# Splitting the tensor engine's per-slot projection matmuls into two halves, interleaved with the state transposes

A Trainium2 kernel in raw Bass, reviewed for correctness before it was run.

## The reference

~~~python
import numpy as np
import jax
import jax.numpy as jnp
def _softmax(x, axis=-1):
    return jax.nn.softmax(x, axis=axis)
def _gelu(x):
    return jax.nn.gelu(x, approximate=True)
def _silu(x):
    return jax.nn.silu(x)
def _sigmoid(x):
    return jax.nn.sigmoid(x)
def _layernorm(x, axis=-1, eps=1e-05):
    m = jnp.mean(x, axis=axis, keepdims=True)
    v = jnp.var(x, axis=axis, keepdims=True)
    return (x - m) / jnp.sqrt(v + eps)
def _scatter_add(tgt, idx, src, axis=0):
    return tgt.at[idx].add(src)
def _segment_sum(src, seg, n):
    return jax.ops.segment_sum(src, seg, n)
kernel_name = 'mk_recurrent_d1_jaxref_r8_84aeb4'
def setup_inputs(seed: int=0):
    np.random.seed(seed)
    _w = jnp.asarray
    def _L0_attn_setup():
        import jax, jax.numpy as jnp
        import numpy as np
        H = 512
        D = 1024
        N = 16
        K = 4
        R = 32
        BATCH = 1
        L = 256
        EPS = 1e-06
        def _rmsnorm(x, w):
            return x * jax.lax.rsqrt(jnp.mean(x * x, axis=-1, keepdims=True) + EPS) * w
        key = jax.random.key(seed)
        ks = jax.random.split(key, 10)
        s = 0.02
        return {'hidden_states': jax.random.normal(ks[0], (BATCH, L, H), jnp.float32), 'W_in': jax.random.normal(ks[1], (2 * D, H), jnp.float32) * s, 'conv_w': jax.random.normal(ks[2], (D, K), jnp.float32) * s, 'conv_b': jax.random.normal(ks[3], (D,), jnp.float32) * s, 'Wx': jax.random.normal(ks[4], (R + 2 * N, D), jnp.float32) * s, 'dt_ln_w': jnp.ones((R,), jnp.float32), 'b_ln_w': jnp.ones((N,), jnp.float32), 'c_ln_w': jnp.ones((N,), jnp.float32), 'Wdt': jax.random.normal(ks[5], (D, R), jnp.float32) * s, 'dt_bias': jax.random.normal(ks[6], (D,), jnp.float32) * s, 'A': -jnp.exp(jax.random.normal(ks[7], (D, N), jnp.float32) * 0.5), 'D_param': jnp.ones((D,), jnp.float32), 'W_out': jax.random.normal(ks[8], (H, D), jnp.float32) * s}
    _L0_attn_in = _L0_attn_setup()
    def _L0_ffn_setup():
        import jax, jax.numpy as jnp
        import numpy as np
        HIDDEN = 512
        INTER = 1376
        key = jax.random.key(seed)
        k0, k1, k2, k3 = jax.random.split(key, 4)
        scale_h = 1.0 / np.sqrt(HIDDEN)
        scale_i = 1.0 / np.sqrt(INTER)
        return {'x': jax.random.normal(k0, (4, 32, HIDDEN), dtype=jnp.float32), 'w_gate': jax.random.normal(k1, (INTER, HIDDEN), dtype=jnp.float32) * scale_h, 'w_up': jax.random.normal(k2, (INTER, HIDDEN), dtype=jnp.float32) * scale_h, 'w_down': jax.random.normal(k3, (HIDDEN, INTER), dtype=jnp.float32) * scale_i}
    _L0_ffn_in = _L0_ffn_setup()
    _d = {'L0_attn_hidden_states': _L0_attn_in['hidden_states'], 'L0_attn_W_in': _L0_attn_in['W_in'], 'L0_attn_conv_w': _L0_attn_in['conv_w'], 'L0_attn_conv_b': _L0_attn_in['conv_b'], 'L0_attn_Wx': _L0_attn_in['Wx'], 'L0_attn_dt_ln_w': _L0_attn_in['dt_ln_w'], 'L0_attn_b_ln_w': _L0_attn_in['b_ln_w'], 'L0_attn_c_ln_w': _L0_attn_in['c_ln_w'], 'L0_attn_Wdt': _L0_attn_in['Wdt'], 'L0_attn_dt_bias': _L0_attn_in['dt_bias'], 'L0_attn_A': _L0_attn_in['A'], 'L0_attn_D_param': _L0_attn_in['D_param'], 'L0_attn_W_out': _L0_attn_in['W_out'], 'L0_ffn_w_gate': _L0_ffn_in['w_gate'], 'L0_ffn_w_up': _L0_ffn_in['w_up'], 'L0_ffn_w_down': _L0_ffn_in['w_down']}
    _x0 = _d['L0_attn_hidden_states']
    _d['L0_attn_hidden_states'] = jax.random.normal(jax.random.fold_in(jax.random.key(seed), 1), (4, 512, 512), dtype=_x0.dtype)
    del _x0
    return _d
def reference(L0_attn_hidden_states, L0_attn_W_in, L0_attn_conv_w, L0_attn_conv_b, L0_attn_Wx, L0_attn_dt_ln_w, L0_attn_b_ln_w, L0_attn_c_ln_w, L0_attn_Wdt, L0_attn_dt_bias, L0_attn_A, L0_attn_D_param, L0_attn_W_out, L0_ffn_w_gate, L0_ffn_w_up, L0_ffn_w_down):
    def _L0_attn_ref(hidden_states, W_in, conv_w, conv_b, Wx, dt_ln_w, b_ln_w, c_ln_w, Wdt, dt_bias, A, D_param, W_out):
        import jax, jax.numpy as jnp
        import numpy as np
        H = 512
        D = 1024
        N = 16
        K = 4
        R = 32
        BATCH = 1
        L = 256
        EPS = 1e-06
        def _rmsnorm(x, w):
            return x * jax.lax.rsqrt(jnp.mean(x * x, axis=-1, keepdims=True) + EPS) * w
        proj = hidden_states @ W_in.T
        u, gate = jnp.split(proj, 2, axis=-1)
        x = jnp.transpose(u, (0, 2, 1))
        x = jax.lax.conv_general_dilated(x, conv_w[:, None, :], window_strides=(1,), padding=[(K - 1, 0)], dimension_numbers=('NCH', 'OIH', 'NCH'), feature_group_count=D)
        u = jax.nn.silu(jnp.transpose(x, (0, 2, 1)) + conv_b)
        ssm_p = u @ Wx.T
        dt, Bm, Cm = jnp.split(ssm_p, [R, R + N], axis=-1)
        dt = _rmsnorm(dt, dt_ln_w)
        Bm = _rmsnorm(Bm, b_ln_w)
        Cm = _rmsnorm(Cm, c_ln_w)
        delta = jax.nn.softplus(dt @ Wdt.T + dt_bias)
        def step(state, xs):
            d_t, B_t, C_t, u_t = xs
            dA = jnp.exp(d_t[..., None] * A)
            state = dA * state + (d_t * u_t)[..., None] * B_t[:, None, :]
            y_t = jnp.einsum('bdn,bn->bd', state, C_t)
            return (state, y_t)
        init = jnp.zeros((hidden_states.shape[0], D, N), hidden_states.dtype)
        xs = (jnp.swapaxes(delta, 0, 1), jnp.swapaxes(Bm, 0, 1), jnp.swapaxes(Cm, 0, 1), jnp.swapaxes(u, 0, 1))
        _, ys = jax.lax.scan(step, init, xs)
        y = jnp.swapaxes(ys, 0, 1) + u * D_param
        y = y * jax.nn.silu(gate)
        return y @ W_out.T
    def _L0_ffn_ref(x, w_gate, w_up, w_down):
        import jax, jax.numpy as jnp
        import numpy as np
        HIDDEN = 512
        INTER = 1376
        gate = jax.nn.silu(jnp.einsum('bsh,ih->bsi', x, w_gate))
        up = jnp.einsum('bsh,ih->bsi', x, w_up)
        return jnp.einsum('bsi,hi->bsh', gate * up, w_down)
    x = L0_attn_hidden_states
    xn = _layernorm(x, axis=-1)
    s = _L0_attn_ref(xn, L0_attn_W_in, L0_attn_conv_w, L0_attn_conv_b, L0_attn_Wx, L0_attn_dt_ln_w, L0_attn_b_ln_w, L0_attn_c_ln_w, L0_attn_Wdt, L0_attn_dt_bias, L0_attn_A, L0_attn_D_param, L0_attn_W_out)
    g = _silu(_L0_ffn_ref(xn, L0_ffn_w_gate, L0_ffn_w_up, L0_ffn_w_down))
    x = x + s * g
    return x
_drawn_inputs = setup_inputs
def setup_inputs(seed=0):
    import zlib
    import numpy as np
    out = dict(_drawn_inputs(seed))
    spreads = {'L0_attn_dt_ln_w': (1.0, 0.2),
     'L0_attn_b_ln_w': (1.0, 0.2),
     'L0_attn_c_ln_w': (1.0, 0.2),
     'L0_attn_D_param': (1.0, 0.2)}
    factors = {}
    for name, (base, spread) in spreads.items():
        noise = np.random.default_rng([zlib.crc32(name.encode()), seed]).standard_normal(out[name].shape)
        drawn = base * np.exp(spread * noise) if base else spread * noise
        out[name] = jnp.asarray(drawn.astype(out[name].dtype))
    for name, factor in factors.items():
        out[name] = (out[name] * factor).astype(out[name].dtype)
    return out
~~~

## The kernel before

This version passed the check below.

Parts that the change does not touch are left out, as marked.

~~~python
import numpy as np
import concourse.bass as bass
from concourse import mybir
from concourse.alu_op_type import AluOpType as ALU
from contextlib import ExitStack
NB, T, H, D, N, R, KC, I = 4, 512, 512, 1024, 16, 32, 4, 1376
P = 128
KH, KD, KI, TC = H // P, D // P, -(-I // P), T // P
HF = 2
JH = KD // HF
UNITS = N * HF
SLOTS = 2 * UNITS
SCANS = UNITS * JH
PAIRS = KD // 2
F = R + 2 * N
G = R + 1
FN = F + 1
LN_EPS, RMS_EPS = 1e-5, 1e-6
Z_MAX = 88.0
W_RING, HI_RING, B_RING, U_RING, H_BANKS = 2, 2, 2, 3, 2
FFN0, GATE1, OUT0, U0, DOWN0, GATE0 = 0, 11, 13, 17, 21, 27
ENTRIES = 29
TAIL_DOWN, TAIL_OUT = 29, 35
FIRST = [U0, U0 + 1, U0 + 2, U0 + 3, GATE0, GATE0 + 1]
RING_FIRST = list(range(OUT0)) + [U0, DOWN0, U0 + 1] + list(range(DOWN0 + 1, GATE0))
RING_MID = list(range(OUT0, U0)) + list(range(DOWN0, GATE0))
LAST = list(range(OUT0, U0)) + 2 * [TAIL_DOWN + d for d in range(6)] + [TAIL_OUT + o for o in range(4)]
N_SPLIT, N_MADE = 19, 15
LEAD = 4
Q_FFN, Q_GATE1, Q_XT = 0, 22, 26
S_OUT = 23
GATE0_AT = (45, 46, 49, 50)
U_AT = (31, 32, 34, 35, 37, 38, 40, 41)
DOWN_AT = {33: (0, range(0, 4)), 36: (0, range(4, 8)), 39: (0, range(8, 11)),
# ... lines 35 to 37 left out
DOWN_BANK, DOWN_SILU = (1, 1, 0, 1), {43: 0, 48: 1, 58: 2, 62: 3}
U_BANK, GATE0_BANK = (2, 0), (2, 0, 1, 2)
SSM_AT = {47: (0, 1), 48: (2, 3)}
S_YB1, S_Z1, S_OT, S_YB0, S_SQ, S_DTT, S_Z0 = 1, 5, 32, 36, 52, 53, 54
S_TAIL_DOWN, S_TAIL_OUT = (33, 41), 50
# ... lines 43 to 51 left out
ORDINAL = {job[0]: o for o, job in enumerate(split_order(True))}
MADE = [(o, job[0], job[1]) for o, job in enumerate(split_order(True)) if o < N_MADE]
HI_AT = {q + 1: (o, k) for o, k, q in MADE}
LO_AT = {q + 2: (o, k) for o, k, q in MADE}
def handed_over(u):
    return (0, 2) if 11 <= u < 23 else () if u in (29, 30) else (0,)
OFF = [(u, c) for u in range(UNITS) for c in handed_over(u)]
OFF_ADDS = [(u, c) for u, c in OFF if u % N > 0]
ON = [(u, c) for u in range(UNITS) for c in range(TC) if (u, c) not in OFF]
# ... lines 61 to 95 left out
def build(nc, x, w_ring, w_x, w_dt, conv_w, conv_b, a_par, d_par, ln_w, ident_d, out):
    fp32 = mybir.dt.float32
    fp32r = mybir.dt.float32r
    ACT = mybir.ActivationFunctionType
    AX = mybir.AxisListType
    ctx = ExitStack()
    with ctx:
        def sb(name, shape, dtype=fp32):
            return ctx.enter_context(nc.sbuf_tensor("sb_" + name, shape, dtype))
        def ps(name):
            return ctx.enter_context(nc.psum_tensor(name, [P, T], fp32))
        def sem(name):
            return ctx.enter_context(nc.semaphore(name))
# ... lines 109 to 139 left out
        S = sb("S", [P, KI, T])
# ... lines 141 to 152 left out
        w_cache = nc.dram_tensor("w_cache", [N_SPLIT, P, 2, 2, H], fp32, kind="Internal").ap()
        b_dram = [nc.dram_tensor(f"b_rows{q}", [N, T], fp32, kind="Internal").ap() for q in range(HF)]
# ... lines 155 to 229 left out
        N_CONST = 16 * (len(consts) + 1)
# ... lines 231 to 261 left out
        def _(sp):
# ... lines 263 to 266 left out
            def row(m):
                sp.dma_start(bb[:, m % B_RING, :], b_dram[m % UNITS // N][m % N, :].partition_broadcast(P)).then_inc(b_in[m % B_RING], 16)
            def keep(o, buf):
                sp.dma_start(w_cache[o], w_sp[:, buf].bitcast(fp32)).then_inc(wc_out[buf], 16)
            for t in range(TC):
                sp.dma_start(xio[:, t, :], x[0, t * P:(t + 1) * P, :]).then_inc(x0_in[t], 16)
# ... lines 273 to 283 left out
            def sequence(b, first, last):
# ... lines 285 to 303 left out
                def from_cache(o):
                    c = b + 1 if o < 2 else b
                    if o < 2:
                        sp.wait_ge(gt_ps, c * KD + 4 - 2 * o)
                    elif o < GATE1 + 2:
                        sp.wait_ge(fu_ps, b * KI + o - 1)
                    elif o < GATE1 + 4:
                        sp.wait_ge(gt_ps, b * KD + JH + 2 * (o - GATE1 - 2) + 2)
                    else:
                        if first:
                            for r in range(HI_RING):
                                sp.wait_ge(wc_out[r], 16 * (2 + len(range(r, min(o - 1, N_MADE), 2))))
                        sp.wait_ge(u_ps, (b + 1) * KD + 2 * (o - GATE1 - 4) + 2)
                    sp.dma_start(w_sp[:, o % HI_RING].bitcast(fp32), w_cache[o]).then_inc(wl_in[o % HI_RING], 16)
                for what, k, after in load_order(first, last):
                    if after == "x_last":
                        sp.wait_ge(out_dma, b * 16)
                    if what == "row":
                        sp.wait_ge(dBu_done, b * SLOTS + 2 * k + 2)
                        row(k + B_RING)
                    elif what == "used":
# ... lines 325 to 346 left out
        def _(act):
# ... lines 348 to 357 left out
            def ln_apply(c, t):
                if t == 0:
                    act.wait_ge(ln_rstd, 2 * c + 2)
                nc.scalar.activation(xio[:, t, :], xio[:, t, :], ACT.Identity, bias=rstd[:, 2, t:t + 1],
                                     scale=rstd[:, 1, t:t + 1]).then_inc(xn_done, 1)
            def round_w(slot, buf):
                nc.scalar.copy(w_hi[:, buf], ring[:, slot]).then_inc(hi_done, 1)
            def round_first(p):
                act.wait_ge(w_in[p % W_RING], 16 * (p // W_RING + 1))
                if p >= HI_RING:
                    act.wait_ge(u_ps, 2 * (p - HI_RING + 1))
                if p >= 2 * HI_RING:
                    act.wait_ge(wc_out[p % HI_RING], 16)
                round_w(p % W_RING, p % HI_RING)
            def round_entry(b, o, k):
                act.wait_ge(w_in[slot_of(b, k)], loaded(b, k))
                act.wait_ge(wc_out[o % HI_RING], 16 * (2 + o // 2))
                if o < 2:
                    act.wait_ge(gt_ps, b * KD + JH)
                elif o < GATE1 + 2:
                    act.wait_ge(fu_ps, b * KI + o - 1)
                elif o < GATE1 + 4:
                    act.wait_ge(gt_ps, b * KD + JH + 2 * (o - GATE1 - 2) + 2)
                else:
                    act.wait_ge(u_ps, (b + 1) * KD + 2 * (o - GATE1 - 4) + 2)
                round_w(slot_of(b, k), o % HI_RING)
            def first_tap(c, j, bank):
                act.wait_ge(u_ps, c * KD + j + 1)
                if not (isinstance(c, int) and c == 0):
                    act.wait_ge(v_done, c * PAIRS)
# ... lines 388 to 433 left out
            def gate_tanh(c, j, bank):
                act.wait_ge(gt_ps, c * KD + j + 1)
                nc.scalar.activation(sgate[:, j, :], bank[:, :], ACT.Tanh, scale=0.5).then_inc(gtt_done, 1)
            for t in range(TC):
# ... lines 438 to 468 left out
            def sequence(b, first, last):
# ... lines 470 to 481 left out
                def side(s):
# ... lines 483 to 485 left out
                    if s % 2 == 0 and 0 <= t < KI:
                        act.wait_ge(fg_ps, b * KI + t + 1)
                        if t == 0 and not first:
                            act.wait_ge(dn_ps, b * 3 * KH)
                        nc.scalar.activation(S[:, t, :], pj[2 * t % 3][:, :], ACT.Tanh, scale=0.5).then_inc(fth_done, 1)
                    j = s - S_Z1 - 3 + JH
                    if JH <= j < KD:
                        if j == JH and not first:
                            act.wait_ge(dBu_done, b * SLOTS)
                        softplus_exp(b, j, pj[3])
                    if s == S_Z1 + 7:
# ... lines 497 to 567 left out
                for s in range(SLOTS):
                    decay(s)
                    side(s)
                    for i, c in OFF:
                        if s == 2 * i + 2 + c // 2:
                            take_state(b, i, c, first)
                        elif s == 2 * i + 2 + c // 2 - SLOTS and not first:
                            take_state(b - 1, i, c, False)
                    if s == 1 and not first:
# ... lines 577 to 582 left out
        def _(pool):
            pool.wait_ge(init_done, 2)
            def power_ln(c):
                pool.wait_ge(ln_var, c + 1)
                nc.gpsimd.tensor_tensor(rstd[:, 1, :], rstd[:, 0, :], half[:, 0:TC], ALU.pow).then_inc(ln_rstd, 1)
                pool.wait_ge(ln_rstd, 2 * c + 1)
                nc.gpsimd.tensor_tensor(rstd[:, 2, :], mv[:, 0, :], rstd[:, 1, :], ALU.mult).then_inc(ln_rstd, 1)
            def power_rms(c):
                pool.wait_ge(mse_done, (c + 1) * 2)
                nc.gpsimd.tensor_tensor(ms[:, 2].rearrange("p c g -> p (c g)"), ms[:, 1].rearrange("p c g -> p (c g)"),
                                        half[:, :], ALU.pow).then_inc(rms_done, 1)
            def rest_w(slot, buf, count):
                pool.wait_ge(hi_done, count)
                nc.gpsimd.tensor_tensor(w_lo[:, buf], ring[:, slot], w_hi[:, buf].bitcast(fp32),
                                        ALU.subtract).then_inc(lo_done, 1)
            def conv_silu(c, j):
# ... lines 599 to 611 left out
            def add_part(c_b, i, c):
# ... lines 613 to 615 left out
                if (i - 1, c) in ON:
                    pool.wait_ge(y_done, c_b * len(ON) + done_by(ON, i - 1, c))
                elif before:
                    pool.wait_ge(yp_done, c_b * len(OFF_ADDS) + before[-1] + 1)
                y = yT[:, c, hf * JH * P:(hf + 1) * JH * P]
                nc.gpsimd.tensor_tensor(y, y, part[:, q % 2, :], ALU.add).then_inc(yp_done, 1)
            power_ln(0)
            for p in range(HI_RING):
# ... lines 624 to 631 left out
            def sequence(b, first, last):
                for s in range(SLOTS):
                    i, hf = s // 2, s // UNITS
                    j = hf * JH + 2 * (s % 2)
                    if s == UNITS - 12:
                        pool.wait_ge(b_out[1], (b + 1) * 16)
                    if s == SLOTS - 4 and not last:
                        pool.wait_ge(b_out[0], (b + 2) * 16)
                        if not first:
# ... lines 641 to 655 left out
                    for m, c in OFF_ADDS:
                        if s == 2 * m + 4 + c // 2:
                            add_part(b, m, c)
                        elif s == 2 * m + 4 + c // 2 - SLOTS and not first:
                            add_part(b - 1, m, c)
                    j = s - S_YB1 - 7 + JH
# ... lines 662 to 680 left out
                    if s == S_DTT + 1:
                        power_rms(b + 1)
                    if s >= SLOTS - 2:
                        step_size(b + 1, s - SLOTS + 2)
                        inputs(b + 1, s - SLOTS + 2)
            sequences(pool, sequence)
            for m, c in OFF_ADDS:
                if SLOTS <= 2 * m + 4 and m < UNITS - 1:
                    add_part(NB - 1, m, c)
            for j in range(JH, KD):
                times_gate(NB - 1, j)
        @block.vector
        def _(dve):
            nc.vector.memset(half[:, :], -0.5).then_inc(init_done, 1)
            nc.vector.memset(nrm[:, :, R:G], 1.0).then_inc(init_done, 1)
            xT_bank = [pj[2], pj[3], pj[2], pj[3]]
            def ln_stats(c, t):
                if isinstance(c, int) and c == 0:
                    dve.wait_ge(x0_in[t], 16)
                elif t == 0:
                    dve.wait_ge(x_in, c * 16)
                nc.vector.bn_stats(stats[:, t, :], xio[:, t, :]).then_inc(ln_stat, 1)
            def ln_variance(c):
# ... lines 704 to 707 left out
                dve.wait_ge(ln_aggr, c * 6 + 3)
                nc.vector.tensor_scalar(mv[:, 0, :], mv[:, 0, :], -0.5, None, ALU.mult).then_inc(ln_aggr, 1)
                nc.vector.tensor_tensor(mv[:, 1, :], mv[:, 1, :], mv[:, 1, :], ALU.mult).then_inc(ln_aggr, 1)
                nc.vector.tensor_scalar(mv[:, 2, :], mv[:, 2, :], 1.0 / H, LN_EPS, ALU.mult, ALU.add).then_inc(ln_aggr, 1)
# ... lines 712 to 760 left out
            dve.wait_ge(const_in, N_CONST)
            nc.vector.tensor_scalar(cw[:, :, :], cw[:, :, :], 0.5, None, ALU.mult).then_inc(half_done, 1)
            nc.vector.tensor_scalar(cb[:, :], cb[:, :], 0.5, None, ALU.mult).then_inc(half_done, 1)
            for k in range(KH):
                rest_x(0, k, pj[k])
# ... lines 766 to 780 left out
            def sequence(b, first, last):
                def add_state(c_b, i, c):
# ... lines 783 to 786 left out
                    if n == 0:
                        dve.wait_ge(cs_done, c_b + 1)
                        nc.vector.tensor_scalar(y, hT[c % H_BANKS][:, :], cn, None, ALU.mult).then_inc(y_done, 1)
                    else:
                        if (i - 1, c) in ON:
# ... lines 792 to 794 left out
                        nc.vector.scalar_tensor_tensor(out=y, in0=hT[c % H_BANKS][:, :], scalar=cn, in1=y,
                                                       op0=ALU.mult, op1=ALU.add).then_inc(y_done, 1)
                q_ffn, q_gate1, q_xt = [q + shift(first) for q in (Q_FFN, Q_GATE1, Q_XT)]
                def side(s):
                    if first and 1 <= s < 3:
# ... lines 800 to 804 left out
                    if JH <= j < KD and not first:
                        add_ud(b - 1, j, pj[3])
                    t = (s - q_ffn - 4) // 2
                    if 0 <= t < KI and s % 2 == 0:
                        dve.wait_ge(fth_done, b * KI + t + 1)
                        nc.vector.scalar_tensor_tensor(out=S[:, t, :], in0=S[:, t, :], scalar=1.0, in1=pj[2 * t % 3][:, :],
                                                       op0=ALU.add, op1=ALU.mult).then_inc(fs_done, 1)
                    if 0 <= t < KI and s % 2 == 1:
                        dve.wait_ge(fu_ps, b * KI + t + 1)
                        dve.wait_ge(fs_done, b * KI + t + 1)
                        nc.vector.scalar_tensor_tensor(out=S[:, t, :], in0=S[:, t, :], scalar=0.5, in1=pj[(2 * t + 1) % 3][:, :],
# ... lines 816 to 826 left out
                    if JH <= j < KD:
                        gate_silu(b, j, pj[(Q_GATE1 + j - JH) % 3])
                    e = (s - S_OUT - 4) // 2
                    if (s - S_OUT) % 2 == 0 and 0 <= e < KH and not first:
# ... lines 831 to 848 left out
                    if s - 4 in U_AT:
                        j = U_AT.index(s - 4)
                        taps(b + 1, j, pj[U_BANK[j % 2]])
                    if s == S_SQ:
                        rms_squares(b + 1)
                        weigh(slice(0, TC), pj[3][:, 0:TC * F].rearrange("p (c f) -> p c f", f=F))
                    if s - 4 in GATE0_AT:
                        gate_silu(b + 1, GATE0_AT.index(s - 4), pj[GATE0_BANK[GATE0_AT.index(s - 4)]])
                    if s in DOWN_SILU:
                        ffn_silu(b, DOWN_SILU[s], pj[DOWN_BANK[DOWN_SILU[s]]])
                for s in range(SLOTS):
                    i, part = s // 2, s % 2
                    dve.wait_ge(dBu_done, b * SLOTS + s + 1)
                    for e in range(2):
                        g = 2 * s + e
                        dve.wait_ge(dA_done, b * SCANS + g + 1)
                        nc.vector.tensor_tensor_scan(h[:, i % 2, 2 * part + e, :], dA[g % 2][:, :], dBu[:, dbu_buffer(s), e, :],
                                                     0.0, ALU.mult, ALU.add).then_inc(scan_done, 1)
                    for c in (2 * part, 2 * part + 1):
                        if i > 0 and (i - 1, c) in ON:
                            add_state(b, i - 1, c)
                        elif i == 0 and not first and (UNITS - 1, c) in ON:
                            add_state(b - 1, UNITS - 1, c)
                    side(s)
# ... lines 873 to 887 left out
                dve.wait_ge(last_ps, c + 1)
                scale_g(c, pj[c])
                if c == 0:
                    dve.wait_ge(xr_in, NB * 16)
                dve.wait_ge(og_done, b * TC + c + 1)
                nc.vector.tensor_tensor(xio[:, c, :], gT[:, c, :], xio[:, c, :], ALU.add).then_inc(o_done, 1)
        @block.tensor
        def _(pe):
            def transpose_x(c, k, bank):
                if k == 0:
                    pe.wait_ge(xn_done, (c + 1) * TC)
                for t in range(TC):
                    done = nc.tensor.transpose(bank[:, t * P:(t + 1) * P], xio[:, t, k * P:(k + 1) * P], ident[:, :])
                done.then_inc(xT_ps, 1)
            def first_from_x(bank):
                hi, lo = w_hi[:, 0, 0], w_lo[:, 0, 0]
                pe.wait_ge(hi_done, 1)
                for kk in range(KH):
                    pe.wait_ge(xh_done, kk + 1)
                    nc.tensor.matmul(bank[:, :], hi[:, kk * P:(kk + 1) * P], x_hi[:, kk, :], start=(kk == 0), stop=False)
                pe.wait_ge(lo_done, 1)
                for kk in range(KH):
                    nc.tensor.matmul(bank[:, :], lo[:, kk * P:(kk + 1) * P], x_hi[:, kk, :], start=False, stop=False)
                for kk in range(KH):
                    pe.wait_ge(xT_done, kk + 1)
                    done = nc.tensor.matmul(bank[:, :], hi[:, kk * P:(kk + 1) * P], x_lo[:, kk, :], start=False, stop=(kk == KH - 1))
                done.then_inc(u_ps, 1)
            def from_x(bank, buf, part, ready, new_x=None):
                hi, lo = w_hi[:, buf, part], w_lo[:, buf, part]
                products = [(w, xs, kk) for w, xs in ((lo, x_hi), (hi, x_lo), (hi, x_hi)) for kk in range(KH)]
                for p, (w, xs, kk) in enumerate(products):
                    if new_x is not None and p <= KH:
                        pe.wait_ge(xT_done if p == KH else xh_done, new_x + (KH if p == KH else p + 1))
                    done = nc.tensor.matmul(bank[:, :], w[:, kk * P:(kk + 1) * P], xs[:, kk, :],
                                            start=(p == 0), stop=(p == len(products) - 1))
                done.then_inc(ready, 1)
            def to_ssm(dst, t, j):
                return nc.tensor.matmul(dst, un[:, j, t * P:(t + 1) * P], wx[:, j, :], start=(j == 0), stop=(j == KD - 1))
            def transpose_dt(c, bank):
                pe.wait_ge(nrm_done, c + 1)
                pe.wait_ge(sw_done, c + TC)
                for t in range(TC):
                    done = nc.tensor.matmul(bank[0:G + N, t * P:(t + 1) * P], nrm[:, t, 0:G + N], ident[:, :],
                                            start=True, stop=True)
                done.then_inc(dtT_ps, 1)
            def to_delta(c, j, bank):
                if j == 0:
                    pe.wait_ge(dtT_done, c + 1)
                nc.tensor.matmul(bank[:, :], wdt[:, j * P:(j + 1) * P], dtB[0:G, :],
                                 start=True, stop=True).then_inc(z_ps, 1)
            pe.wait_ge(id_in, 16)
            for t in range(TC):
                pe.wait_ge(xn_done, t + 1)
                for kk in range(KH):
                    done = nc.tensor.transpose(pj[kk][:, t * P:(t + 1) * P], xio[:, t, kk * P:(kk + 1) * P], ident[:, :])
                    if t == TC - 1:
                        done.then_inc(xT_ps, 1)
            first_from_x(first_u_bank[0])
            for j in range(1, KD):
                if j % 2 == 0:
                    pe.wait_ge(lo_done, j // 2 + 1)
                if j >= 5:
                    pe.wait_ge(tap_done, (j - 3) * (KC - 1))
                from_x(first_u_bank[j], j // 2 % HI_RING, j % 2, u_ps)
            pe.wait_ge(const_in, N_CONST)
            for j in range(KD):
# ... lines 954 to 959 left out
            for j in range(2):
                if j == 0:
                    pe.wait_ge(lo_done, 5)
                pe.wait_ge(tap_done, KD * (KC - 1))
                from_x(pj[j], 0, j, gt_ps)
            pe.wait_ge(sq_done, TC)
            transpose_dt(0, dA[0])
            for j in range(JH):
                to_delta(0, j, first_z_bank[j])
            for j in range(2, JH):
                if j == 2:
                    pe.wait_ge(lo_done, 6)
                pe.wait_ge(sg_done, j - 1)
                from_x(pj[j - 2], 1, j - 2, gt_ps)
            pe.wait_ge(del_done, 1)
            def sequence(b, first, last):
                q_ffn, q_gate1, q_xt = [q + shift(first) for q in (Q_FFN, Q_GATE1, Q_XT)]
                def weights(b, k):
                    if k in ORDINAL and ORDINAL[k] < N_MADE and isinstance(b, int) and b == 0:
                        pe.wait_ge(lo_done, split(k))
                    elif k in ORDINAL:
                        pe.wait_ge(wl_in[ORDINAL[k] % HI_RING], cached(b, ORDINAL[k]))
                    else:
                        pe.wait_ge(w_in[slot_of(b, k)], loaded(b, k))
                def y_back(c_b, j, bank):
                    for c in range(TC):
                        done = nc.tensor.transpose(bank[:, c * P:(c + 1) * P], yT[:, c, j * P:(j + 1) * P], ident[:, :])
                    done.then_inc(yb_ps, 1)
                def misc(s):
                    j = s - S_YB1 + JH
                    if JH <= j < KD and not first:
# ... lines 991 to 998 left out
                    if JH <= j < KD:
                        if j > JH:
                            pe.wait_ge(za_done, evacuated(b, j - 1))
                        elif first:
                            pe.wait_ge(del_done, 2)
                        else:
                            pe.wait_ge(yu_done, b * KD)
                        to_delta(b, j, pj[3])
                    if s in (q_xt, q_xt + 2) and not last:
                        for k in (0, 1) if s == q_xt else (2, 3):
                            if k == 0:
                                pe.wait_ge(sg_done, b * KD + 6)
                            elif k == 1:
                                pe.wait_ge(za_done, evacuated(b, KD - 1))
                            else:
# ... lines 1014 to 1032 left out
                        else:
                            pe.wait_ge(y_done, b * len(ON) + done_by(ON, N - 1, TC))
                            pe.wait_ge(yp_done, b * len(OFF_ADDS) + done_by(OFF_ADDS, N - 1, TC))
                            if first:
                                pe.wait_ge(xT_done, (b + 2) * KH)
                            else:
                                pe.wait_ge(o_done, b * TC)
                        y_back(b, j, pj[3])
                    if last:
                        return
                    if s in SSM_AT:
                        if 0 in SSM_AT[s]:
                            pe.wait_ge(u_done, (b + 2) * KD)
                            pe.wait_ge(yu_done, b * KD + JH)
                        for t in SSM_AT[s]:
                            for j in range(KD):
                                done = to_ssm(pj[3][:, t * F:(t + 1) * F], t, j)
                        if TC - 1 in SSM_AT[s]:
                            done.then_inc(ssm_ps, 1)
                    if s == S_DTT:
                        pe.wait_ge(sq_done, b + 1 + TC)
                        transpose_dt(b + 1, pj[3])
                    j = s - S_Z0
                    if 0 <= j < JH:
                        if j > 0:
                            pe.wait_ge(za_done, evacuated(b + 1, j - 1))
                        to_delta(b + 1, j, pj[3])
                def ffn(c, q):
                    t, part = q // 2, q % 2
                    if part == 0:
                        weights(c, FFN0 + t)
                    if q < 3 and isinstance(c, int) and c == 0:
                        pe.wait_ge(*[(sg_done, 3), (sg_done, 4), (del_done, 2)][q])
                    elif q < 2:
                        pe.wait_ge(g_done, (c - 1) * KH + 3 + q)
                    elif q == 2:
                        pe.wait_ge(sg_done, c * KD + JH)
                    elif part == 0:
                        pe.wait_ge(f_done, c * KI + t - 1)
                    else:
                        pe.wait_ge(fs_done, c * KI + t)
                    from_x(pj[q % 3], t % HI_RING, part, fu_ps if part else fg_ps)
                def column(s):
                    if s - q_ffn < 2 * KI:
                        ffn(b, s - q_ffn)
                    if s >= SLOTS - LEAD and not last:
                        ffn(b + 1, s - SLOTS + LEAD)
                    j = s - q_gate1 + JH
                    if JH <= j < KD:
                        if j % 2 == 0:
                            weights(b, GATE1 + (j - JH) // 2)
                        if j == JH:
                            pe.wait_ge(f_done, (b + 1) * KI - 1)
                        elif j == JH + 1:
                            pe.wait_ge(fs_done, (b + 1) * KI)
                        elif j == JH + 2:
                            pe.wait_ge(f_done, (b + 1) * KI)
                        else:
                            pe.wait_ge(sg_done, b * KD + JH + 1)
                        from_x(pj[(Q_GATE1 + j - JH) % 3], (GATE1 + (j - JH) // 2) % HI_RING, j % 2, gt_ps)
                    e, part = (s - S_OUT) // 2, (s - S_OUT) % 2
                    if 0 <= e < KH and not first:
                        if part == 0:
                            weights(b, OUT0 + e)
                            if e < 2:
                                pe.wait_ge(sg_done, b * KD + 7 + e)
                            else:
                                pe.wait_ge(og_done, (b - 1) * KH + e - 1)
                            if e == 0:
                                pe.wait_ge(yg_done, b * KD)
                        for m in range(JH):
                            j = part * JH + m
                            done = nc.tensor.matmul(pj[e % 2][:, :], ring[:, slot_of(b, OUT0 + e), part, m * P:(m + 1) * P], u[:, j, :],
                                                    start=(j == 0), stop=(j == KD - 1))
                        if part == 1:
                            done.then_inc(op_ps, 1)
                    if last:
                        tail(s)
                        return
                    if s in U_AT:
                        j = U_AT.index(s)
                        if j % 2 == 0:
                            weights(b, U0 + j // 2)
                        if j == 1 and first:
                            pe.wait_ge(sg_done, 7)
                        elif j == 1:
                            pe.wait_ge(og_done, (b - 1) * KH + 3)
                        elif j > 1:
                            pe.wait_ge(tap_done, ((b + 1) * KD + j - 1) * (KC - 1))
                        from_x(pj[U_BANK[j % 2]], (GATE1 + 2 + j // 2) % HI_RING, j % 2, u_ps, (b + 1) * KH if j == 0 else None)
                    if s in DOWN_AT:
                        e, ts = DOWN_AT[s]
                        if e == 0 and ts[0] == 0:
                            pe.wait_ge(f_done, (b + 1) * KI)
                            if first:
                                pe.wait_ge(sg_done, KD)
                            else:
                                pe.wait_ge(og_done, b * KH)
                        elif e == 1 and ts[0] == 0:
                            pe.wait_ge(g_done, b * KH + 1)
                        elif ts[0] == 0:
                            pe.wait_ge(sg_done, (b + 1) * KD + e)
                        for t in ts:
                            x3 = 3 * e + t // 4
                            if t % 4 == 0 and (x3 % 2 == 0 or t == 0):
                                weights(b, DOWN0 + x3 // 2)
                            done = nc.tensor.matmul(pj[DOWN_BANK[e]][:, :],
                                                    ring[:, slot_of(b, DOWN0 + x3 // 2), x3 % 2, t % 4 * P:(t % 4 + 1) * P], S[:, t, :],
                                                    start=(t == 0), stop=(t == KI - 1))
                            if t in (3, 7, KI - 1):
                                done.then_inc(dn_ps, 1)
                    if s in GATE0_AT:
                        j = GATE0_AT.index(s)
                        if j % 2 == 0:
                            weights(b, GATE0 + j // 2)
                        if j < 2:
                            pe.wait_ge(tap_done, ((b + 1) * KD + 7 + j) * (KC - 1))
                        elif j == 2:
                            pe.wait_ge(g_done, b * KH + 2)
                        else:
                            pe.wait_ge(sg_done, (b + 1) * KD + 1)
                        from_x(pj[GATE0_BANK[j]], (GATE1 + 6 + j // 2) % HI_RING, j % 2, gt_ps)
                def tail(s):
                    for m in range(2):
                        d = s - S_TAIL_DOWN[m]
                        if 0 <= d < 6:
                            q = U0 + 6 * m + d
                            pe.wait_ge(w_in[slot_of(b, q)], loaded(b, q))
                            if d == 0 and m == 0:
                                pe.wait_ge(f_done, (b + 1) * KI)
                                pe.wait_ge(og_done, b * KH)
                            elif d == 0:
                                pe.wait_ge(yu_done, b * KD + JH)
                            for t in range(2 * d, min(2 * d + 2, KI)):
                                for c in (2 * m, 2 * m + 1):
                                    done = nc.tensor.matmul(pj[c][:, :], S[:, t, c * P:(c + 1) * P], ring[:, slot_of(b, q), t % 2, :],
                                                            start=(t == 0), stop=(t == KI - 1))
                            done.then_inc(tail_ps, 1)
                    j = s - S_TAIL_OUT
                    if 0 <= j < JH:
                        tail_out(b, j)
                for s in range(SLOTS):
                    i, part = s // 2, s % 2
                    if part == 0:
                        pe.wait_ge(scan_done, b * SCANS + (i + 1) * JH)
                    for c in (2 * part, 2 * part + 1):
                        before = (i, c - H_BANKS) if c >= H_BANKS else (i - 1, c + TC - H_BANKS)
                        if not first or before[0] >= 0:
                            if last and before[0] == UNITS - 1:
                                pe.wait_ge(y_done, b * len(ON) + done_by(ON, UNITS - 2, TC) + before[1] + 1)
                            elif before in ON or (UNITS - 1, before[1]) in ON and before[0] < 0:
                                pe.wait_ge(y_done, b * len(ON) + (done_by(ON, *before) if before[0] >= 0 else done_by(ON, UNITS - 1, before[1]) - len(ON)))
                            else:
                                pe.wait_ge(ev_done, b * len(OFF) + (done_by(OFF, *before) if before[0] >= 0 else done_by(OFF, UNITS - 1, before[1]) - len(OFF)))
                        for j in range(JH):
                            done = nc.tensor.transpose(hT[c % H_BANKS][:, j * P:(j + 1) * P], h[:, i % 2, j, c * P:(c + 1) * P],
                                                       ident[:, :])
                        done.then_inc(hT_ps, 1)
                    misc(s)
                    column(s)
            def tail_weights(b, j):
                k = U0 + 12 + j // 2
                if j % 2 == 0:
                    pe.wait_ge(w_in[slot_of(b, k)], loaded(b, k))
                pe.wait_ge(yg_done, b * KD + j + 1)
                return ring[:, slot_of(b, k), j % 2, :]
            def tail_out(b, j):
                w = tail_weights(b, j)
                if j == 0:
                    pe.wait_ge(g_done, (b + 1) * TC)
                for c in range(TC):
                    done = nc.tensor.matmul(pj[c][:, :], u[:, j, c * P:(c + 1) * P], w, start=(j == 0), stop=False)
                if j in (1, 3):
                    done.then_inc(tail_ps, 1)
            sequences(pe, sequence)
            b = NB - 1
            for c in range(TC):
                pe.wait_ge(y_done, b * len(ON) + done_by(ON, UNITS - 2, TC) + c + 1)
                for j in (JH, JH + 1):
                    done = nc.tensor.transpose(tail_bank[j - JH][:, c * P:(c + 1) * P], yT[:, c, j * P:(j + 1) * P], ident[:, :])
                    if c == TC - 1:
                        done.then_inc(yb_ps, 1)
            for j in (JH + 2, JH + 3):
                for c in range(TC):
                    done = nc.tensor.transpose(tail_bank[j - JH][:, c * P:(c + 1) * P], yT[:, c, j * P:(j + 1) * P], ident[:, :])
                done.then_inc(yb_ps, 1)
            for j in range(JH, KD - 2):
# ... lines 1220 to 1225 left out
def kernel(**inputs):
# ... lines 1227 to 1254 left out
    arrays = {
        "x": get("L0_attn_hidden_states"),
        "w_ring": entries,
        "w_x": tiles(get("L0_attn_Wx").T),
        "w_dt": np.concatenate([get("L0_attn_Wdt").T, get("L0_attn_dt_bias")[None]]),
        "conv_w": tiles(get("L0_attn_conv_w")),
        "conv_b": get("L0_attn_conv_b").reshape(KD, P).T,
# ... lines 1262 to 1268 left out
    for name in arrays:
        arrays[name] = np.ascontiguousarray(arrays[name])
        args.append(nc.dram_tensor(name, arrays[name].shape, mybir.dt.float32, kind="ExternalInput").ap())
    out = nc.dram_tensor("out", (NB, T, H), mybir.dt.float32, kind="ExternalOutput").ap()
# ... lines 1273 to 1276 left out
~~~

## The change

In every slot the tensor engine used to issue both state transposes, then the side work, then up to twelve projection matmuls in one block, so the next slot's transposes queued behind that block. This version runs one transpose, the side work and the first half of the projection, then the second transpose and the second half. `from_x` gains a `halves` argument, and each branch of `column` that calls it takes its bank and weight waits in half 0 and posts its completion in half 1. The aim is a steadier supply of transposed states to the vector and scalar engines with unchanged arithmetic.

~~~diff
--- before.py
+++ after.py
@@ -911,17 +911,20 @@
                 for kk in range(KH):
                     pe.wait_ge(xT_done, kk + 1)
                     done = nc.tensor.matmul(bank[:, :], hi[:, kk * P:(kk + 1) * P], x_lo[:, kk, :], start=False, stop=(kk == KH - 1))
                 done.then_inc(u_ps, 1)
-            def from_x(bank, buf, part, ready, new_x=None):
+            def from_x(bank, buf, part, ready, new_x=None, halves=(0, 1)):
                 hi, lo = w_hi[:, buf, part], w_lo[:, buf, part]
                 products = [(w, xs, kk) for w, xs in ((lo, x_hi), (hi, x_lo), (hi, x_hi)) for kk in range(KH)]
                 for p, (w, xs, kk) in enumerate(products):
+                    if p // 6 not in halves:
+                        continue
                     if new_x is not None and p <= KH:
                         pe.wait_ge(xT_done if p == KH else xh_done, new_x + (KH if p == KH else p + 1))
                     done = nc.tensor.matmul(bank[:, :], w[:, kk * P:(kk + 1) * P], xs[:, kk, :],
                                             start=(p == 0), stop=(p == len(products) - 1))
-                done.then_inc(ready, 1)
+                if 1 in halves:
+                    done.then_inc(ready, 1)
             def to_ssm(dst, t, j):
                 return nc.tensor.matmul(dst, un[:, j, t * P:(t + 1) * P], wx[:, j, :], start=(j == 0), stop=(j == KD - 1))
             def transpose_dt(c, bank):
                 pe.wait_ge(nrm_done, c + 1)
@@ -1056,13 +1059,15 @@
                     if 0 <= j < JH:
                         if j > 0:
                             pe.wait_ge(za_done, evacuated(b + 1, j - 1))
                         to_delta(b + 1, j, pj[3])
-                def ffn(c, q):
+                def ffn(c, q, half):
                     t, part = q // 2, q % 2
-                    if part == 0:
+                    if half == 0 and part == 0:
                         weights(c, FFN0 + t)
-                    if q < 3 and isinstance(c, int) and c == 0:
+                    if half == 1:
+                        pass
+                    elif q < 3 and isinstance(c, int) and c == 0:
                         pe.wait_ge(*[(sg_done, 3), (sg_done, 4), (del_done, 2)][q])
                     elif q < 2:
                         pe.wait_ge(g_done, (c - 1) * KH + 3 + q)
                     elif q == 2:
@@ -1070,68 +1075,76 @@
                     elif part == 0:
                         pe.wait_ge(f_done, c * KI + t - 1)
                     else:
                         pe.wait_ge(fs_done, c * KI + t)
-                    from_x(pj[q % 3], t % HI_RING, part, fu_ps if part else fg_ps)
-                def column(s):
+                    from_x(pj[q % 3], t % HI_RING, part, fu_ps if part else fg_ps, halves=(half,))
+                def column(s, half):
                     if s - q_ffn < 2 * KI:
-                        ffn(b, s - q_ffn)
+                        ffn(b, s - q_ffn, half)
                     if s >= SLOTS - LEAD and not last:
-                        ffn(b + 1, s - SLOTS + LEAD)
+                        ffn(b + 1, s - SLOTS + LEAD, half)
                     j = s - q_gate1 + JH
                     if JH <= j < KD:
-                        if j % 2 == 0:
+                        if half == 0 and j % 2 == 0:
                             weights(b, GATE1 + (j - JH) // 2)
-                        if j == JH:
+                        if half == 1:
+                            pass
+                        elif j == JH:
                             pe.wait_ge(f_done, (b + 1) * KI - 1)
                         elif j == JH + 1:
                             pe.wait_ge(fs_done, (b + 1) * KI)
                         elif j == JH + 2:
                             pe.wait_ge(f_done, (b + 1) * KI)
                         else:
                             pe.wait_ge(sg_done, b * KD + JH + 1)
-                        from_x(pj[(Q_GATE1 + j - JH) % 3], (GATE1 + (j - JH) // 2) % HI_RING, j % 2, gt_ps)
+                        from_x(pj[(Q_GATE1 + j - JH) % 3], (GATE1 + (j - JH) // 2) % HI_RING, j % 2, gt_ps, halves=(half,))
                     e, part = (s - S_OUT) // 2, (s - S_OUT) % 2
                     if 0 <= e < KH and not first:
-                        if part == 0:
+                        if part == 0 and half == 0:
                             weights(b, OUT0 + e)
                             if e < 2:
                                 pe.wait_ge(sg_done, b * KD + 7 + e)
                             else:
                                 pe.wait_ge(og_done, (b - 1) * KH + e - 1)
                             if e == 0:
                                 pe.wait_ge(yg_done, b * KD)
-                        for m in range(JH):
+                        for m in (2 * half, 2 * half + 1):
                             j = part * JH + m
                             done = nc.tensor.matmul(pj[e % 2][:, :], ring[:, slot_of(b, OUT0 + e), part, m * P:(m + 1) * P], u[:, j, :],
                                                     start=(j == 0), stop=(j == KD - 1))
-                        if part == 1:
+                        if part == 1 and half == 1:
                             done.then_inc(op_ps, 1)
                     if last:
-                        tail(s)
+                        if half == 1:
+                            tail(s)
                         return
                     if s in U_AT:
                         j = U_AT.index(s)
-                        if j % 2 == 0:
+                        if half == 0 and j % 2 == 0:
                             weights(b, U0 + j // 2)
-                        if j == 1 and first:
+                        if half == 1:
+                            pass
+                        elif j == 1 and first:
                             pe.wait_ge(sg_done, 7)
                         elif j == 1:
                             pe.wait_ge(og_done, (b - 1) * KH + 3)
                         elif j > 1:
                             pe.wait_ge(tap_done, ((b + 1) * KD + j - 1) * (KC - 1))
-                        from_x(pj[U_BANK[j % 2]], (GATE1 + 2 + j // 2) % HI_RING, j % 2, u_ps, (b + 1) * KH if j == 0 else None)
+                        from_x(pj[U_BANK[j % 2]], (GATE1 + 2 + j // 2) % HI_RING, j % 2, u_ps, (b + 1) * KH if j == 0 else None, (half,))
                     if s in DOWN_AT:
                         e, ts = DOWN_AT[s]
-                        if e == 0 and ts[0] == 0:
+                        ts = ts[:2] if half == 0 else ts[2:]
+                        if 0 not in ts:
+                            pass
+                        elif e == 0:
                             pe.wait_ge(f_done, (b + 1) * KI)
                             if first:
                                 pe.wait_ge(sg_done, KD)
                             else:
                                 pe.wait_ge(og_done, b * KH)
-                        elif e == 1 and ts[0] == 0:
+                        elif e == 1:
                             pe.wait_ge(g_done, b * KH + 1)
-                        elif ts[0] == 0:
+                        else:
                             pe.wait_ge(sg_done, (b + 1) * KD + e)
                         for t in ts:
                             x3 = 3 * e + t // 4
                             if t % 4 == 0 and (x3 % 2 == 0 or t == 0):
@@ -1142,17 +1155,19 @@
                             if t in (3, 7, KI - 1):
                                 done.then_inc(dn_ps, 1)
                     if s in GATE0_AT:
                         j = GATE0_AT.index(s)
-                        if j % 2 == 0:
+                        if half == 0 and j % 2 == 0:
                             weights(b, GATE0 + j // 2)
-                        if j < 2:
+                        if half == 1:
+                            pass
+                        elif j < 2:
                             pe.wait_ge(tap_done, ((b + 1) * KD + 7 + j) * (KC - 1))
                         elif j == 2:
                             pe.wait_ge(g_done, b * KH + 2)
                         else:
                             pe.wait_ge(sg_done, (b + 1) * KD + 1)
-                        from_x(pj[GATE0_BANK[j]], (GATE1 + 6 + j // 2) % HI_RING, j % 2, gt_ps)
+                        from_x(pj[GATE0_BANK[j]], (GATE1 + 6 + j // 2) % HI_RING, j % 2, gt_ps, halves=(half,))
                 def tail(s):
                     for m in range(2):
                         d = s - S_TAIL_DOWN[m]
                         if 0 <= d < 6:
@@ -1187,10 +1202,11 @@
                         for j in range(JH):
                             done = nc.tensor.transpose(hT[c % H_BANKS][:, j * P:(j + 1) * P], h[:, i % 2, j, c * P:(c + 1) * P],
                                                        ident[:, :])
                         done.then_inc(hT_ps, 1)
-                    misc(s)
-                    column(s)
+                        if c % 2 == 0:
+                            misc(s)
+                        column(s, c % 2)
             def tail_weights(b, j):
                 k = U0 + 12 + j // 2
                 if j % 2 == 0:
                     pe.wait_ge(w_in[slot_of(b, k)], loaded(b, k))
~~~

## The check

The check is the build for the chip, then a run in the instruction-level simulator with its race detector on. The run must end, and the outputs must be finite and agree with the reference within bounds. The ways it can end:

A. it passes
B. a data race: two accesses to the same memory (SBUF, PSUM or DRAM) that nothing orders, a PSUM bank conflict among them
C. a semaphore race: a wait that different increments can meet, or an increment or clear that is not ordered with a wait and can change what the wait sees
D. deadlock or hang: instructions wait on each other for ever, whether the build finds the cycle, the simulator stops, or the run times out
E. NaN or inf turns up in an output or on the way
F. wrong values: finite, but they differ from the reference by more than the check allows
G. a read of memory that was never written or still holds another tile's data, or an access out of bounds
H. the build refuses the kernel: no space, an operand or instruction that the hardware rules do not allow, or a check of the builder such as low-precision accumulation
I. the chip stops the program with an error

## The review, before the run

**Split arithmetic.** `products` has 12 entries, so `p // 6` gives 0..5 and 6..11. `start` stays at p=0 and `stop` at p=11. `then_inc` runs only under `1 in halves`, so `fg_ps`, `fu_ps`, `gt_ps` and `u_ps` keep their counts. OUT runs m=0,1 then 2,3 and posts `op_ps` once. DOWN cuts `ts` at two; `range(8, 11)` becomes 8,9 and 10, and the increments at 3, 7 and `KI - 1` remain. `tail` runs once, in half 1. Prologue calls keep both halves.

**Accumulation groups.** A transpose now falls inside an open group, but it writes `hT` while the group is in `pj[0..2]`. The Trainium skill's PSUM page limits the clearing by a first matmul to its own bank and quadrants. Safe.

**hT order.** The order over c is unchanged, so `hT_ps` counts still match. The even states handed to ACT are still transposed first.

**Deadlock.** The odd transpose of PE slot s now follows the waits of `misc(s)` and half 0. DVE needs that transpose in `add_state` at slot s+2, so those waits may reach no later than DVE `side(s+1)`; before, `side(s+2)` was allowed. Visible cases:
- U j=2 at PE 34 needs taps 0 at DVE 35. Later U entries are also at s+1.
- FFN part 0 needs `f_done` of t-2, at s+1. Part 1 needs `fs_done` of t-1, at s+1.
- The first gate1 wait is met at `q_ffn`+23, against PE `q_ffn`+22.
- FFN q=1 at PE 61 needs DOWN_SILU 62.
- OUT e=0 at PE 23 and GATE0 at 45..50 are at s+1 or earlier, taking the usual lag of four for `gate_silu`.
- `to_delta` waits for ACT `side(s+2)`. The visible schedule needs only DVE scans of s+1 for that, so this closes.

The DVE slots of `add_ud` and of the `rest_x` calls inside the sequence are not shown. A lag of three for `add_ud` would close a cycle.

**Ordering lost.** Half 0 no longer follows the odd transpose's `y_done` wait, so each bank needs its own guard. These have explicit waits:
- FFN: `g_done`, `sg_done`, `f_done` and `fs_done`.
- Gate1: `f_done`, `fs_done` and `sg_done`.
- OUT: `sg_done` and `og_done`.
- U j≥1: `sg_done` or `og_done`, then `tap_done`.
- DOWN: `sg_done`, `og_done` and `g_done`.
- GATE0: `tap_done`, `g_done` and `sg_done`.

**Least trusted place: U j=0.** It writes `pj[2]` (`U_BANK[0]`) at PE 31. That bank last held transposed x, k=2 (`xT_bank = [pj[2], pj[3], pj[2], pj[3]]`), which `rest_x` reads on DVE. The only guard is `new_x`. At p=0 it waits for `xh_done` at `new_x + 1`, which covers k=0. `xT_done` is awaited only at p=4, after four matmuls have written `pj[2]`.

In the first sequence `q_xt` is 26, so k=2 is transposed at PE 28. Before, PE 31 also waited for the `y_done` of (15,1), posted at DVE slot 32, and so followed `side(31)`.

Now p=0 follows only T(15,2), whose `ev_done` comes from ACT slot 32. ACT's decay for that slot needs DVE scans of slot 31. PE 30 waited for the add of (14,3) at DVE 31. Together these prove DVE only through `side(30)`.

Softplus consumes `misc` output three slots later. The pair spacing `q_xt`, `q_xt + 2` also fits a lag of three under the s+1 pattern. That puts `rest_x` for k=2 at DVE 31, unordered with the write. A lag of two would be safe, and the hidden lines do not settle it. Later sequences run x four slots earlier and are safe.

**Other.** Weight waits stay ahead of first use. Shapes, dtypes and the summation order within each bank are unchanged. No new uninitialised read appears.

Chances: A 0.38, B 0.41, C 0.01, D 0.16, E 0.005, F 0.015, G 0.01, H 0.005, I 0.005.

Forecast: B

## The result

The version failed with a data race.

~~~text
PsumBankConflict: PSUM bank conflict (core 0): PE WRITE(pj2) and the earlier DVE READ(pj2) both use PSUM bank 2, partitions 0-31, and nothing orders them: the earlier instruction is DVE instruction #205 and engine PE is only synchronized with DVE instructions through #204. Two engines may not access one 2048-byte PSUM bank within the same 32-partition quadrant at the same time, reads included and whether or not their bytes overlap (here partitions 0-127 on DVE and 0-127 on PE): the bank is one single-ported RAM per partition and the hardware does not arbitrate. On trn2 the NEFF runs to completion and NRT reports TRAINIUM_NC_ERROR_TYPE_PSUM_COLLISION (NRT_EXEC_COMPLETED_WITH_ERR, code 1004), a colliding read can return corrupted data and a colliding Activation or DVE write is mostly dropped; measured for every pairing of a PE write, an Activation read or write and a DVE read or write in one block, clean across quadrants and across banks. Order the two with a semaphore wait, or put them on different banks. (neuron-cc's scheduler fences such pairs, in a pass concourse does not run; Tile serializes the accesses to each PSUM bank.)
Prior Instruction I-5016 : DVE TensorTensor wait:S[xh_done]>=7 out=[dt.float32r@sb_x_lo_set+1024:[[2048, 128], [1, 512]]] in=[dt.float32@pj2_set:[[512, 128], [1, 512]], dt.float32@sb_x_hi_set+1024:[[2048, 128], [1, 512]]] op=AluOpType.subtract  update:S[xT_done]++1
Current Instruction I-8780 :  PE Matmult wait:S[xh_done]>=5 out=[dt.float32@pj2_set:[[512, 128], [1, 512]]] in=[dt.float32r@sb_x_hi_set:[[2048, 128], [1, 512]], dt.float32r@sb_w_sp_set+3072:[[4096, 128], [1, 128]]] start_tensor_calc=True stop_tensor_calc=False tile_size=(128, 128) tile_position=(0, 0) 
~~~

## The repair

A later version passed the same check. Against the failing version:

~~~diff
--- before.py
+++ after.py
@@ -1117,18 +1117,20 @@
                         if half == 1:
                             tail(s)
                         return
                     if s in U_AT:
                         j = U_AT.index(s)
                         if half == 0 and j % 2 == 0:
                             weights(b, U0 + j // 2)
                         if half == 1:
                             pass
+                        elif j == 0:
+                            pe.wait_ge(xT_done, (b + 1) * KH + 3)
                         elif j == 1 and first:
                             pe.wait_ge(sg_done, 7)
                         elif j == 1:
                             pe.wait_ge(og_done, (b - 1) * KH + 3)
                         elif j > 1:
                             pe.wait_ge(tap_done, ((b + 1) * KD + j - 1) * (KC - 1))
                         from_x(pj[U_BANK[j % 2]], (GATE1 + 2 + j // 2) % HI_RING, j % 2, u_ps, (b + 1) * KH if j == 0 else None, (half,))
                     if s in DOWN_AT:
                         e, ts = DOWN_AT[s]
~~~

## Why

**What the tool names.** The earlier access is a DVE subtract that reads `pj2`, writes `sb_x_lo_set+1024` and waits `S[xh_done]>=7`. With `KH` = 4 and 512 columns per chunk, this is chunk k=2 of the low part of x for c=1. It posts `S[xT_done]++1`.

The later access is a PE matmul into `pj2` with `start_tensor_calc=True`, waiting `S[xh_done]>=5`. In `from_x` the wait at p=0 is `new_x + 1`, with `new_x` = `(b + 1) * KH`. Five therefore means b=0, p=0. Only U j=0 passes `new_x`, and it writes `pj[U_BANK[0]]`, which is `pj[2]`. The weight operand agrees: `sb_w_sp_set+3072` is buffer 13 % 2 = 1, low half, part 0.

**Why nothing orders them.** The j chain in `if s in U_AT:` has branches for j == 1 and j > 1. At j == 0 it adds no wait for the bank. The only guard is inside `from_x`:
- p = 0..3 wait `xh_done` at 5..8;
- p = 4 waits `xT_done` at 8.

The wait at p=4 covers the subtract of k=2, but by then four matmuls have gone into `pj2`. The first has `start` set and replaces the transposed x that the subtract still needs.

**Why the earlier version passed.** `column(s)` used to follow both transposes. U j=0 is at PE slot 31 (`U_AT[0]`). There the c=3 transpose first waits for `y_done` of (15,1), since `before` is `(i, c - H_BANKS)`. DVE posts that add in slot 32, after `side(31)`. That unrelated wait also covered the x read.

The change calls `column(s, c % 2)` inside the loop over c, so half 0 now runs after the c=2 transpose alone. At that point PE has the add of (14,3), which DVE posts in slot 31 just before `side(31)`. The message says PE is synchronized through #204 and the read is #205. This fits the subtract being the first instruction of `side(31)`. The identity of #204 is not printed and the `rest_x` slot lies in omitted lines, so that placement is inferred.

**The repair.** It adds one branch, `elif j == 0:`, with `pe.wait_ge(xT_done, (b + 1) * KH + 3)`. For b=0 the value is 7. The prologue posts four, then k=0, 1, 2 post the fifth to seventh, so 7 is exactly the completion of the reported read. The subtract itself waited for `xh_done` 7, so the high part of k=2 is also done. DVE issues these subtracts in order, so the earlier use of the bank by k=0 is covered too.

This is a cure: the overwrite now waits for its last reader, and no check is bypassed. It should add no cycle, because the same half already waited for 8 at p=4 and p = 0..3 post nothing. The rest of the half-splitting is untouched by the repair and is not the fault; it passes with this line added.

**Not settled.** The runs do not show whether the high-part rounding of k=2 was also unordered with p=0, nor whether later values of b had the same gap. The tool stopped at b=0, and the new wait covers every b.

## On a chip

Yes, harm is possible: the Trainium skill's PSUM page reports that two engines on one bank and quadrant at the same time end with status 1004 and that colliding reads return wrong data, and the tool message says the same. By the code alone, a matmul that lands before the subtract would replace the transposed x in `pj2` and spoil the low part of chunk k=2. Whether the two overlap in real timing was not run.

## The review in hindsight

The review was right about the letter and the place. The deciding step was asking, for each bank, which wait still stood before half 0 once the odd transpose had moved behind it. That led to "The only guard is `new_x`" and to "`xT_done` is awaited only at p=4, after four matmuls have written `pj[2]`." It also named the wait that had given the old order, `y_done` of (15,1), and how far PE's knowledge of DVE now reached. The tool's step from #204 to #205 fits that boundary.

It left the slot of `rest_x` open because those lines are omitted, which was fair, and its margin over a pass was accordingly thin.

"Later sequences run x four slots earlier and are safe" was stated without its grounds, and the definition of `shift` is among the omitted lines. The printed code supports the four slots: `ffn(b + 1, s - SLOTS + LEAD)` issues q = 0..3 of the next sequence with `LEAD` = 4, so that sequence has to start at q = 4. The failing run, which stopped at b=0, neither confirms nor refutes the safety.

## What to carry to other kernels

When work is moved ahead of a wait, list what that wait ordered besides its own purpose, and check that each buffer touched by the moved work has a guard of its own. For a PSUM bank that is used again, the wait must cover every reader of the old contents and stand before the first matmul that writes it. A wait placed later among the group's matmuls for the sake of operands comes too late for the bank.
